# The overflow decision of the mixture-of-experts stage: the row count at which all engines take the dense fallback instead of the slot-based expert path

A Trainium2 kernel in raw Bass, reviewed for correctness before it was run.

## The reference

~~~python
import numpy as np
import jax
import jax.numpy as jnp
def _softmax(x, axis=-1):
    return jax.nn.softmax(x, axis=axis)
def _gelu(x):
    return jax.nn.gelu(x, approximate=True)
def _silu(x):
    return jax.nn.silu(x)
def _sigmoid(x):
    return jax.nn.sigmoid(x)
def _layernorm(x, axis=-1, eps=1e-05):
    m = jnp.mean(x, axis=axis, keepdims=True)
    v = jnp.var(x, axis=axis, keepdims=True)
    return (x - m) / jnp.sqrt(v + eps)
def _scatter_add(tgt, idx, src, axis=0):
    return tgt.at[idx].add(src)
def _segment_sum(src, seg, n):
    return jax.ops.segment_sum(src, seg, n)
kernel_name = 'mk_adaln_d1_jaxref_r8_470208'
def setup_inputs(seed: int=0):
    np.random.seed(seed)
    _w = jnp.asarray
    def _L0_attn_setup():
        import jax, jax.numpy as jnp
        import numpy as np
        EPS = 1e-08
        C_RGLRU = 8.0
        def rmsnorm(x, w):
            rms = jnp.sqrt(jnp.mean(x * x, axis=-1, keepdims=True) + EPS)
            return w * (x / rms)
        def causal_depthwise_conv(x, conv_w, conv_b):
            K = conv_w.shape[0]
            S = x.shape[1]
            xp = jnp.pad(x, ((0, 0), (K - 1, 0), (0, 0)))
            y = sum((conv_w[k] * xp[:, k:k + S, :] for k in range(K)))
            return y + conv_b
        def rg_lru(x, ga_W, ga_b, gx_W, gx_b, a_param):
            r = jax.nn.sigmoid(x @ ga_W + ga_b)
            i = jax.nn.sigmoid(x @ gx_W + gx_b)
            log_a = -C_RGLRU * jax.nn.softplus(a_param) * r
            a = jnp.exp(log_a)
            mult = jnp.sqrt(-jnp.expm1(2.0 * log_a))
            b = mult * (i * x)
            def combine(c1, c2):
                a1, b1 = c1
                a2, b2 = c2
                return (a1 * a2, a2 * b1 + b2)
            _, h = jax.lax.associative_scan(combine, (a, b), axis=1)
            return h
        D, H, F, K, B, S = (256, 256, 768, 4, 2, 256)
        key = jax.random.key(seed)
        ks = jax.random.split(key, 16)
        def lin(k, fan_in, shape):
            return jax.random.normal(k, shape, jnp.float32) * fan_in ** (-0.5)
        return {'x': jax.random.normal(ks[0], (B, S, D), jnp.float32), 'norm1_w': jnp.ones((D,), jnp.float32), 'left_W': lin(ks[1], D, (D, H)), 'left_b': jnp.zeros((H,), jnp.float32), 'right_W': lin(ks[2], D, (D, H)), 'right_b': jnp.zeros((H,), jnp.float32), 'conv_w': lin(ks[3], K, (K, H)), 'conv_b': jnp.zeros((H,), jnp.float32), 'ga_W': lin(ks[4], H, (H, H)), 'ga_b': jnp.zeros((H,), jnp.float32), 'gx_W': lin(ks[5], H, (H, H)), 'gx_b': jnp.zeros((H,), jnp.float32), 'a_param': jax.random.uniform(ks[6], (H,), jnp.float32, 0.5, 3.0), 'out_W': lin(ks[7], H, (H, D)), 'out_b': jnp.zeros((D,), jnp.float32), 'norm2_w': jnp.ones((D,), jnp.float32), 'up1_W': lin(ks[8], D, (D, F)), 'up1_b': jnp.zeros((F,), jnp.float32), 'up2_W': lin(ks[9], D, (D, F)), 'up2_b': jnp.zeros((F,), jnp.float32), 'down_W': lin(ks[10], F, (F, D)), 'down_b': jnp.zeros((D,), jnp.float32)}
    _L0_attn_in = _L0_attn_setup()
    def _L0_ffn_setup():
        import jax, jax.numpy as jnp
        import numpy as np
        B, S, H, F, E = (4, 256, 256, 1024, 8)
        TOP_K = 2
        def _moe_forward(hidden_states, gate_w, w1, b1, w2, b2):
            b, s, h = hidden_states.shape
            tokens = hidden_states.reshape(-1, h)
            T = tokens.shape[0]
            router_logits = tokens @ gate_w
            router_probs = jax.nn.softmax(router_logits, axis=-1)
            top_w, top_idx = jax.lax.top_k(router_probs, TOP_K)
            top_w = top_w / jnp.sum(top_w, axis=-1, keepdims=True)
            cw = jnp.zeros((T, E), dtype=tokens.dtype)
            cw = cw.at[jnp.arange(T)[:, None], top_idx].add(top_w)
            combined = jnp.zeros((T, h), dtype=tokens.dtype)
            for e in range(E):
                hmid = jax.nn.gelu(tokens @ w1[e] + b1[e], approximate=False)
                out_e = hmid @ w2[e] + b2[e]
                combined = combined + cw[:, e:e + 1] * out_e
            return combined.reshape(b, s, h) + hidden_states
        key = jax.random.key(seed)
        ks = jax.random.split(key, 7)
        scale = 0.02
        return {'hidden_states': jax.random.normal(ks[0], (B, S, H), dtype=jnp.float32), 'gate_w': jax.random.normal(ks[1], (H, E), dtype=jnp.float32) * scale, 'w1': jax.random.normal(ks[2], (E, H, F), dtype=jnp.float32) * scale, 'b1': jnp.zeros((E, F), dtype=jnp.float32), 'w2': jax.random.normal(ks[3], (E, F, H), dtype=jnp.float32) * scale, 'b2': jnp.zeros((E, H), dtype=jnp.float32)}
    _L0_ffn_in = _L0_ffn_setup()
    _L0_c = _w((lambda *s: np.random.randn(*s).astype(np.float32) * 0.05)(4, 256))
    _L0_wmod = _w((lambda *s: np.random.randn(*s).astype(np.float32) * 0.05)(256, 6 * 256) * 256 ** (-0.5))
    _d = {'L0_attn_x': _L0_attn_in['x'], 'L0_attn_norm1_w': _L0_attn_in['norm1_w'], 'L0_attn_left_W': _L0_attn_in['left_W'], 'L0_attn_left_b': _L0_attn_in['left_b'], 'L0_attn_right_W': _L0_attn_in['right_W'], 'L0_attn_right_b': _L0_attn_in['right_b'], 'L0_attn_conv_w': _L0_attn_in['conv_w'], 'L0_attn_conv_b': _L0_attn_in['conv_b'], 'L0_attn_ga_W': _L0_attn_in['ga_W'], 'L0_attn_ga_b': _L0_attn_in['ga_b'], 'L0_attn_gx_W': _L0_attn_in['gx_W'], 'L0_attn_gx_b': _L0_attn_in['gx_b'], 'L0_attn_a_param': _L0_attn_in['a_param'], 'L0_attn_out_W': _L0_attn_in['out_W'], 'L0_attn_out_b': _L0_attn_in['out_b'], 'L0_attn_norm2_w': _L0_attn_in['norm2_w'], 'L0_attn_up1_W': _L0_attn_in['up1_W'], 'L0_attn_up1_b': _L0_attn_in['up1_b'], 'L0_attn_up2_W': _L0_attn_in['up2_W'], 'L0_attn_up2_b': _L0_attn_in['up2_b'], 'L0_attn_down_W': _L0_attn_in['down_W'], 'L0_attn_down_b': _L0_attn_in['down_b'], 'L0_ffn_gate_w': _L0_ffn_in['gate_w'], 'L0_ffn_w1': _L0_ffn_in['w1'], 'L0_ffn_b1': _L0_ffn_in['b1'], 'L0_ffn_w2': _L0_ffn_in['w2'], 'L0_ffn_b2': _L0_ffn_in['b2'], 'L0_c': _L0_c, 'L0_wmod': _L0_wmod}
    _x0 = _d['L0_attn_x']
    _d['L0_attn_x'] = jax.random.normal(jax.random.fold_in(jax.random.key(seed), 1), (4, 256, 256), dtype=_x0.dtype)
    del _x0
    return _d
def reference(L0_attn_x, L0_attn_norm1_w, L0_attn_left_W, L0_attn_left_b, L0_attn_right_W, L0_attn_right_b, L0_attn_conv_w, L0_attn_conv_b, L0_attn_ga_W, L0_attn_ga_b, L0_attn_gx_W, L0_attn_gx_b, L0_attn_a_param, L0_attn_out_W, L0_attn_out_b, L0_attn_norm2_w, L0_attn_up1_W, L0_attn_up1_b, L0_attn_up2_W, L0_attn_up2_b, L0_attn_down_W, L0_attn_down_b, L0_ffn_gate_w, L0_ffn_w1, L0_ffn_b1, L0_ffn_w2, L0_ffn_b2, L0_c, L0_wmod):
    def _L0_attn_ref(x, norm1_w, left_W, left_b, right_W, right_b, conv_w, conv_b, ga_W, ga_b, gx_W, gx_b, a_param, out_W, out_b, norm2_w, up1_W, up1_b, up2_W, up2_b, down_W, down_b):
        import jax, jax.numpy as jnp
        import numpy as np
        EPS = 1e-08
        C_RGLRU = 8.0
        def rmsnorm(x, w):
            rms = jnp.sqrt(jnp.mean(x * x, axis=-1, keepdims=True) + EPS)
            return w * (x / rms)
        def causal_depthwise_conv(x, conv_w, conv_b):
            K = conv_w.shape[0]
            S = x.shape[1]
            xp = jnp.pad(x, ((0, 0), (K - 1, 0), (0, 0)))
            y = sum((conv_w[k] * xp[:, k:k + S, :] for k in range(K)))
            return y + conv_b
        def rg_lru(x, ga_W, ga_b, gx_W, gx_b, a_param):
            r = jax.nn.sigmoid(x @ ga_W + ga_b)
            i = jax.nn.sigmoid(x @ gx_W + gx_b)
            log_a = -C_RGLRU * jax.nn.softplus(a_param) * r
            a = jnp.exp(log_a)
            mult = jnp.sqrt(-jnp.expm1(2.0 * log_a))
            b = mult * (i * x)
            def combine(c1, c2):
                a1, b1 = c1
                a2, b2 = c2
                return (a1 * a2, a2 * b1 + b2)
            _, h = jax.lax.associative_scan(combine, (a, b), axis=1)
            return h
        gelu = lambda t: jax.nn.gelu(t, approximate=False)
        xn = rmsnorm(x, norm1_w)
        left = gelu(xn @ left_W + left_b)
        right = rg_lru(causal_depthwise_conv(xn @ right_W + right_b, conv_w, conv_b), ga_W, ga_b, gx_W, gx_b, a_param)
        x1 = left * right @ out_W + out_b + x
        x1n = rmsnorm(x1, norm2_w)
        mlp = gelu(x1n @ up1_W + up1_b) * (x1n @ up2_W + up2_b) @ down_W + down_b
        return mlp + x1
    def _L0_ffn_ref(hidden_states, gate_w, w1, b1, w2, b2):
        import jax, jax.numpy as jnp
        import numpy as np
        B, S, H, F, E = (4, 256, 256, 1024, 8)
        TOP_K = 2
        def _moe_forward(hidden_states, gate_w, w1, b1, w2, b2):
            b, s, h = hidden_states.shape
            tokens = hidden_states.reshape(-1, h)
            T = tokens.shape[0]
            router_logits = tokens @ gate_w
            router_probs = jax.nn.softmax(router_logits, axis=-1)
            top_w, top_idx = jax.lax.top_k(router_probs, TOP_K)
            top_w = top_w / jnp.sum(top_w, axis=-1, keepdims=True)
            cw = jnp.zeros((T, E), dtype=tokens.dtype)
            cw = cw.at[jnp.arange(T)[:, None], top_idx].add(top_w)
            combined = jnp.zeros((T, h), dtype=tokens.dtype)
            for e in range(E):
                hmid = jax.nn.gelu(tokens @ w1[e] + b1[e], approximate=False)
                out_e = hmid @ w2[e] + b2[e]
                combined = combined + cw[:, e:e + 1] * out_e
            return combined.reshape(b, s, h) + hidden_states
        return _moe_forward(hidden_states, gate_w, w1, b1, w2, b2)
    x = L0_attn_x
    mod = (_silu(L0_c) @ L0_wmod).reshape(L0_c.shape[0], 6, 1, -1)
    sa, ca, ga, sb, cb, gb = (mod[:, 0], mod[:, 1], mod[:, 2], mod[:, 3], mod[:, 4], mod[:, 5])
    ga = (2 * (ga >= 0) - 1) * jnp.maximum(jnp.abs(ga), 0.25)
    gb = (2 * (gb >= 0) - 1) * jnp.maximum(jnp.abs(gb), 0.25)
    h = _layernorm(x, axis=-1) * (1 + ca) + sa
    x = x + ga * _L0_attn_ref(h, L0_attn_norm1_w, L0_attn_left_W, L0_attn_left_b, L0_attn_right_W, L0_attn_right_b, L0_attn_conv_w, L0_attn_conv_b, L0_attn_ga_W, L0_attn_ga_b, L0_attn_gx_W, L0_attn_gx_b, L0_attn_a_param, L0_attn_out_W, L0_attn_out_b, L0_attn_norm2_w, L0_attn_up1_W, L0_attn_up1_b, L0_attn_up2_W, L0_attn_up2_b, L0_attn_down_W, L0_attn_down_b)
    h = _layernorm(x, axis=-1) * (1 + cb) + sb
    x = x + gb * _L0_ffn_ref(h, L0_ffn_gate_w, L0_ffn_w1, L0_ffn_b1, L0_ffn_w2, L0_ffn_b2)
    return x
_drawn_inputs = setup_inputs
def setup_inputs(seed=0):
    import zlib
    import numpy as np
    out = dict(_drawn_inputs(seed))
    spreads = {'L0_attn_norm1_w': (1.0, 0.2),
     'L0_attn_left_b': (0.0, 0.614),
     'L0_attn_right_b': (0.0, 0.53),
     'L0_attn_conv_b': (0.0, 0.563),
     'L0_attn_ga_b': (0.0, 0.8),
     'L0_attn_gx_b': (0.0, 0.8),
     'L0_attn_out_b': (0.0, 0.1),
     'L0_attn_norm2_w': (1.0, 0.2),
     'L0_attn_up1_b': (0.0, 0.437),
     'L0_attn_up2_b': (0.0, 0.464),
     'L0_attn_down_b': (0.0, 0.335),
     'L0_ffn_b1': (0.0, 0.8),
     'L0_ffn_b2': (0.0, 0.478)}
    factors = {'L0_attn_ga_W': 6.829, 'L0_attn_a_param': 8.0, 'L0_ffn_w1': 3.099, 'L0_ffn_w2': 2.89}
    for name, (base, spread) in spreads.items():
        noise = np.random.default_rng([zlib.crc32(name.encode()), seed]).standard_normal(out[name].shape)
        drawn = base * np.exp(spread * noise) if base else spread * noise
        out[name] = jnp.asarray(drawn.astype(out[name].dtype))
    for name, factor in factors.items():
        out[name] = (out[name] * factor).astype(out[name].dtype)
    return out
~~~

## The kernel before

This version passed the check below.

Parts that the change does not touch are left out, as marked.

~~~python
from contextlib import ExitStack
import concourse.bass as bass
from concourse import mybir
ALU = mybir.AluOpType
ACT = mybir.ActivationFunctionType
F32 = mybir.dt.float32
F32R = mybir.dt.float32r
I32 = mybir.dt.int32
P = 128
HT = 512
CAP = 320
class Order:
    def __init__(self):
        self.filled, self.drained, self.at, self.next = [0] * 8, [0] * 8, {}, 0
    def take(self, key, drains=1, bank=None):
        b = self.next if bank is None else bank
        self.next = (b + 1) % 8
        self.filled[b] += 1
        self.at[key] = (b, self.filled[b], self.drained[b])
        self.drained[b] += drains
    def loop(self, key, bank):
        self.at[key] = (bank, self.filled[bank], self.drained[bank])
# ... lines 23 to 33 left out
def adaln_block(nc, I, out):
    B, S, D = I["L0_attn_x"].shape
    H = I["L0_attn_left_W"].shape[1]
    F = I["L0_attn_up1_W"].shape[1]
    _, E = I["L0_ffn_gate_w"].shape
    FE = I["L0_ffn_w1"].shape[2]
    T = B * S
    NH = T // HT
    TT = T // P
    TH = HT // P
    BH = HT // S
    KD, KH, KF, KE = D // P, H // P, F // P, FE // P
    TAPS = I["L0_attn_conv_w"].shape[0]
    PAD = TAPS - 1
    assert KD == 2 and KH == KD and KF == 6 and NH == 2 and BH == 2 and E == 8 and KE == 8
    EPACK = KD * FE
# ... lines 50 to 105 left out
    with ctx:
        sem = lambda n: ctx.enter_context(nc.semaphore(n))
        bank = [ctx.enter_context(nc.psum_tensor(f"bank{b}", [P, HT], F32)) for b in range(8)]
# ... lines 109 to 144 left out
        slot_base = new("slot_base", [E])
        overflow = new("overflow", [1], I32)
        slot_a, slot_b = new("slot_a", [TT], I32), new("slot_b", [TT], I32)
        b1_own = new("b1_own", [2, KE])
# ... lines 149 to 157 left out
        EB = EPACK * 4
        first = [("right", H), ("left", H), ("ga", H), ("gx", H), ("out", D)]
        NA = len(first) * KD * D
        o_wa = top[0]
        wa_hi, wa_lo = new("wa_hi", [len(first), KD, D], F32R), new("wa_lo", [len(first), KD, D], F32R)
        NM = KD * F
# ... lines 164 to 172 left out
        TB = KD * T * 4
# ... lines 174 to 180 left out
        HB = HT * 4
# ... lines 182 to 208 left out
        y_a, y_b = at("y_a", o_r1 + TB, [TT, D]), at("y_b", o_r1 + 2 * TB, [TT, D])
        CB4 = CAP * 4
        own_hi = at("own_hi", o_r1 + 3 * TB, [KE, CAP], F32R)
        own_lo = at("own_lo", o_r1 + 3 * TB + KE * CB4, [KE, CAP], F32R)
        assert 3 * TB + 2 * KE * CB4 <= 2 * KF * T * 4
        ST = (CAP + P - 1) // P
        LAST = CAP - (ST - 1) * P
        own_raw = at("own_raw", o_t, [4, CAP])
        o_c = o_t + 4 * CB4
        xe_hi = [at(f"xe_hi{s}", o_c + 2 * s * CB4, [KD, CAP], F32R) for s in range(2)]
        xe_lo = [at(f"xe_lo{s}", o_c + (4 + 2 * s) * CB4, [KD, CAP], F32R) for s in range(2)]
        xe_tok = [at(f"xe_tok{s}", o_c + 8 * CB4 + s * ST * D * 4, [ST, D]) for s in range(2)]
        assert 12 * CB4 + 2 * ST * D * 4 <= 12 * HB and 2 * ST * D * 4 <= 4 * BH * (S + PAD) * 4
# ... lines 222 to 229 left out
        SA, CA, GA, SB, CB, GB = range(6)
# ... lines 231 to 256 left out
        consts2_done, sel_done = sem("consts2_done"), sem("sel_done")
        h2_tok_done, overflow_done, slots_done = sem("h2_tok_done"), sem("overflow_done"), sem("slots_done")
        rest_done, weights_done = sem("rest_done"), sem("weights_done")
        rows_filled, a_scattered, b_scattered = sem("rows_filled"), sem("a_scattered"), sem("b_scattered")
# ... lines 261 to 281 left out
        x_rows = nc.dram_tensor("x_rows", (E * CAP, D), F32, kind="Internal").ap()
        y_rows = nc.dram_tensor("y_rows", (E * CAP, D), F32, kind="Internal").ap()
        whole = (ST - 1) * P
        fills = (E * CAP + T - 1) // T
        def overflowed(engine):
            engine.wait_ge(overflow_done, 1)
            return engine.value_load(overflow[0:1, 0:1], min_val=0, max_val=1)
        block = ctx.enter_context(nc.Block())
        @block.sync
        def _(sp):
# ... lines 292 to 320 left out
            xr = I["L0_attn_x"].rearrange("b s d -> (b s) d")
            for first_row in range(0, E * CAP, T):
                n = min(T, E * CAP - first_row)
                sp.dma_start(x_rows[first_row:first_row + n], xr[0:n]).then_inc(rows_filled, 16)
            sp.wait_ge(rows_filled, 16 * fills)
            ov = overflowed(sp)
            with sp.If(ov == 0):
                def rows_of(buf, e):
                    r = buf.rearrange("(e c) d -> e c d", c=CAP)[bass.ds(e, 1)]
                    return (r[:, 0:whole].rearrange("e (k p) d -> p (e k) d", p=P), r[:, whole:].rearrange("e c d -> c e d"))
                def load_x(e, s):
# ... lines 332 to 380 left out
        def _(pe):
# ... lines 382 to 599 left out
            def expert(i, s, last):
# ... lines 601 to 605 left out
                for f in range(KE):
                    b, _, need = order.at[("s1", f % 4)]
                    pe.wait_ge(drained[b], e * (KE // 4) + need + f // 4)
                    for c in range(KD):
                        for t, (l, r) in enumerate(three([w[s][:, c, f * P:(f + 1) * P] for w in (w1_hi, w1_lo)], (xe_hi[s][:, c, :], xe_lo[s][:, c, :]))):
                            ins = nc.tensor.matmul(bank[b][:, 0:CAP], l, r, start=(c == 0 and t == 0), stop=(c == KD - 1 and t == 2))
                    end(ins, b)
                if not last:
# ... lines 614 to 642 left out
        def _(act):
# ... lines 644 to 804 left out
            def x_hi(e, s):
                for dt in range(KD):
                    b, base, _ = order.at[("rest", dt)]
                    act.wait_ge(filled[b], e + base + 1)
                    nc.scalar.activation(xe_hi[s][:, dt, :], bank[b][:, 0:CAP], ACT.Copy).then_inc(xe_hi_done, 1)
            def expert(i, s, last):
                e = i * 2 + s
                nc.scalar.activation(b1_own[:, s, :], b1c[:, bass.ds(e * KE, KE)], ACT.Copy).then_inc(bias_done, 1)
                act.wait_ge(bias_done, e + 1)
                for f in range(KE):
                    b, base, _ = order.at[("s1", f % 4)]
                    act.wait_ge(filled[b], e * (KE // 4) + base + f // 4 + 1)
                    if f >= 4:
                        act.wait_ge(own_lo_done, e * KE + f - 3)
                    nc.scalar.activation(own_raw[:, f % 4, :], bank[b][:, 0:CAP], ACT.Gelu, bias=b1_own[:, s, f:f + 1]).then_inc(drained[b], 1)
                    if f == 3 and not last:
                        act.wait_ge(raw1_in, e * 16 + 32)
# ... lines 822 to 837 left out
        def _(dve):
# ... lines 839 to 851 left out
            for e in range(E):
                slot_base_ready = st.mark(nc.vector.memset(slot_base[:, e:e + 1], float(e * CAP + 1)))
            dve.sem_inc(g_free, 4)
            for s in range(2):
                dve.sem_inc(y_out[s], 32)
            def ln_stats(tile):
# ... lines 858 to 862 left out
                last.then_inc(mv_done, 1)
            def ln_apply(tile, dst, n, empties=None):
                hf = (n - 1) % NH
                dve.wait_ge(std_done, n)
# ... lines 867 to 885 left out
            until_drained("mod")
            st.mark(nc.vector.tensor_scalar(mod[:, 2 * CA:2 * CA + 2, :], mod[:, 2 * CA:2 * CA + 2, :], 1.0, None, ALU.add))
            scales = st.mark(nc.vector.tensor_scalar(mod[:, 2 * CB:2 * CB + 2, :], mod[:, 2 * CB:2 * CB + 2, :], 1.0, None, ALU.add))
            ln_apply(x_tiles(1), xhat, 2).then_inc(xhat_done, 1)
            st.need(scales)
            def modulate(key, hf, scale, shift):
                for dt in range(KD):
                    b, ps = full((key, hf, dt))
                    for q in range(BH):
                        bb = hf * BH + q
                        nc.vector.tensor_scalar(hT[:, dt, bb * S:(bb + 1) * S], ps[:, q * S:(q + 1) * S],
                                                M(scale, dt, bb), M(shift, dt, bb), ALU.mult, ALU.add).then_inc(drained[b], 1)
            modulate("xh", 0, CA, SA)
            modulate("xh", 1, CA, SA)
            def rms_inverse(key, hf, n):
                until_drained(key)
                nc.vector.reciprocal(rinv[:, hf, :], rms[:, hf, :]).then_inc(rinv_done, 1)
            def rms_apply(key, hf, src, w):
                b, ps = full(key)
                for dt in range(KD):
                    until_drained((src[0], hf, dt), src[1])
                for dt in range(KD):
                    ins = nc.vector.scalar_tensor_tensor(out=xn[:, dt, hs[hf]], in0=hT[:, dt, hs[hf]], scalar=C(w, dt), in1=ps[:],
                                                         op0=ALU.mult, op1=ALU.mult)
                    ins.then_inc(drained[b], 1)
                until_drained(key, 2)
            def rms_lo(key, hf, n):
                b, _, _ = order.at[key]
                for dt in range(KD):
                    dve.wait_ge(n_hi_done, KD * (n - 1) + dt + 1)
                    ins = nc.vector.tensor_tensor(n_lo[:, dt, hs[hf]], xn[:, dt, hs[hf]], n_hi[:, dt, hs[hf]].bitcast(F32), ALU.subtract)
                    ins.then_inc(n_lo_done, 1)
            until_drained("vec")
            st.link(nc.vector.tensor_tensor(lru[:, 0, :], cols[:, row["right_b"]:row["right_b"] + KH],
                                            cols[:, row["conv_w"] + PAD * KH:row["conv_w"] + TAPS * KH], ALU.mult))
            nc.vector.tensor_tensor(lru[:, 7, :], lru[:, 0, :], cols[:, row["conv_b"]:row["conv_b"] + KH], ALU.add).then_inc(lru_done, 1)
            rms_inverse(("ms", 0), 0, 1)
            rms_inverse(("ms", 1), 1, 2)
            rms_apply(("rb", 0), 0, ("xh", 2), "norm1_w")
            rms_lo(("rb", 0), 0, 1)
            b, ps = full("b1")
            nc.vector.tensor_copy(b1c[:], ps[:, 0:E * KE]).then_inc(drained[b], 1)
            def bounded(g, s1, s2):
                st.mark(nc.vector.tensor_scalar(s1, g, 0.0, 2.0, ALU.is_ge, ALU.mult))
                st.link(nc.vector.tensor_scalar(s2, g, -1.0, None, ALU.mult))
                st.link(nc.vector.tensor_tensor(s2, s2, g, ALU.max))
                st.link(nc.vector.tensor_scalar(s2, s2, 0.25, None, ALU.max))
                st.link(nc.vector.scalar_tensor_tensor(out=g, in0=s1, scalar=-1.0, in1=s2, op0=ALU.add, op1=ALU.mult))
            for g in range(2):
                b, ps = full(("gb", g))
                nc.vector.tensor_copy(gbb[:, 2 * g:2 * g + 2, :], ps[:].rearrange("p (b d) -> p b d", b=2)).then_inc(drained[b], 1)
            until_drained(("gb", 0))
            until_drained(("gb", 1))
            for g in range(B):
                bounded(gbb[:, g, :], tmp[:, 6, 0:D], tmp[:, 7, 0:D])
            for which in (GA, GB):
                bounded(mod[:, 2 * which:2 * which + 2, :], small[:, 8:16].rearrange("p (k b) -> p k b", k=2),
                        small[:, 16:24].rearrange("p (k b) -> p k b", k=2))
            def conv(n):
                hf, m = n // KH, n % KH
                until_drained(("right", hf, m), 2)
                for k in range(PAD):
                    ins = nc.vector.scalar_tensor_tensor(
                        out=u[:, m, hs[hf]].rearrange("p (b s) -> p b s", b=BH), in0=rbuf[:, n, :, k:k + S],
                        scalar=C("conv_w", k * KH + m), in1=u[:, m, hs[hf]].rearrange("p (b s) -> p b s", b=BH),
                        op0=ALU.mult, op1=ALU.add)
                    if k < PAD - 1:
                        st.link(ins)
                ins.then_inc(conv_done, 1)
            st.need(pads)
            for n in range(NH * KH):
                conv(n)
                if n == 1:
                    rms_apply(("rb", 1), 1, ("xh", 2), "norm1_w")
                    rms_lo(("rb", 1), 1, 2)
            a_par = cols[:, row["a_param"]:row["a_param"] + KH]
            st.link(nc.vector.tensor_scalar(lru[:, 0, :], a_par, -1.0, None, ALU.mult))
            nc.vector.tensor_tensor(lru[:, 1, :], lru[:, 0, :], a_par, ALU.min).then_inc(abs_done, 1)
            dve.wait_ge(abs_done, 2)
            st.link(nc.vector.tensor_scalar(lru[:, 2, :], lru[:, 1, :], 2.0, None, ALU.add))
            st.link(nc.vector.reciprocal(lru[:, 2, :], lru[:, 2, :]))
            st.link(nc.vector.tensor_tensor(lru[:, 2, :], lru[:, 2, :], lru[:, 1, :], ALU.mult))
            st.link(nc.vector.tensor_tensor(lru[:, 3, :], lru[:, 2, :], lru[:, 2, :], ALU.mult))
            SERIES = 9
            st.link(nc.vector.tensor_scalar(lru[:, 4, :], lru[:, 3, :], 1.0 / (2 * SERIES + 1), None, ALU.mult))
            for k in range(SERIES - 1, 0, -1):
                st.link(nc.vector.scalar_tensor_tensor(out=lru[:, 4, :], in0=lru[:, 4, :], scalar=1.0 / (2 * k + 1), in1=lru[:, 3, :],
                                                       op0=ALU.add, op1=ALU.mult))
            st.link(nc.vector.scalar_tensor_tensor(out=lru[:, 4, :], in0=lru[:, 4, :], scalar=1.0, in1=lru[:, 2, :], op0=ALU.add, op1=ALU.mult))
            st.link(nc.vector.tensor_scalar(lru[:, 3, :], a_par, 0.0, 0.5, ALU.max, ALU.mult))
            st.link(nc.vector.tensor_tensor(lru[:, 3, :], lru[:, 3, :], lru[:, 4, :], ALU.add))
            st.link(nc.vector.tensor_scalar(lru[:, 5, :], lru[:, 3, :], -16.0, None, ALU.mult))
            nc.vector.tensor_scalar(lru[:, 6, :], lru[:, 3, :], 8.0, None, ALU.mult).then_inc(lru_done, 1)
            dve.wait_ge(u_lo_done, NH * KH)
            def u_of(k):
                return u[:, k % KH, hs[k // KH]]
            for k in range(4):
                until_drained(("gate", k // KH, k % KH, 1))
                iu = st.mark(nc.vector.tensor_tensor(u_of(k), u_of(k), tmp[:, 4 + k, :], ALU.mult))
            st.need(iu)
            for k in range(4):
                dve.wait_ge(root_out, k + 1)
                st.link(nc.vector.scalar_tensor_tensor(out=tmp[:, k, :], in0=tmp[:, 8 + k, :], scalar=1.0, in1=tmp[:, k, :],
                                                       op0=ALU.add, op1=ALU.mult))
                st.link(nc.vector.tensor_tensor(u_of(k), u_of(k), tmp[:, k, :], ALU.mult))
                for q in range(BH):
                    uq = u_of(k)[:, q * S:(q + 1) * S]
                    last = st.mark(nc.vector.tensor_tensor_scan(uq, tmp[:, 8 + k, q * S:(q + 1) * S], uq, 0.0, ALU.mult, ALU.add))
                st.need(last)
                until_drained(("left", k // KH, k % KH))
                nc.vector.tensor_tensor(u_of(k), gel[:, k % KH, hs[k // KH]], u_of(k), ALU.mult).then_inc(y_done, 1)
            for hf in range(NH):
                for dt in range(KD):
                    b, ps = full(("out", hf, dt))
                    nc.vector.scalar_tensor_tensor(out=hT[:, dt, hs[hf]], in0=ps[:], scalar=C("out_b", dt), in1=hT[:, dt, hs[hf]],
                                                   op0=ALU.add, op1=ALU.add).then_inc(drained[b], 1)
            for hf in range(NH):
                rms_inverse(("ms2", hf), hf, hf + 3)
            for hf in range(NH):
                rms_apply(("rb2", hf), hf, ("out", 1), "norm2_w")
                rms_lo(("rb2", hf), hf, hf + 3)
            for n in range(NH * KF):
                hf, m = n // KF, n % KF
                until_drained(("up1", hf, m))
                b, ps = full(("up2", hf, m))
                if n >= 4:
                    dve.wait_ge(v_lo_done, n - 3)
                nc.vector.scalar_tensor_tensor(out=tmp[:, 4 + n % 4, :], in0=ps[:], scalar=C("up2_b", m), in1=tmp[:, n % 4, :],
                                               op0=ALU.add, op1=ALU.mult).then_inc(drained[b], 1)
            until_drained(("xr", 1, 1))
            for hf in range(NH):
                for dt in range(KD):
                    b, ps = full(("down", hf, dt))
                    nc.vector.scalar_tensor_tensor(out=tmp[:, 8 + dt, :], in0=ps[:], scalar=C("down_b", dt), in1=hT[:, dt, hs[hf]],
                                                   op0=ALU.add, op1=ALU.add).then_inc(drained[b], 1)
                    until_drained(("down", hf, dt))
                    for q in range(BH):
                        bb = hf * BH + q
                        xs = xT[:, dt, bb * S:(bb + 1) * S]
                        ins = nc.vector.scalar_tensor_tensor(out=xs, in0=tmp[:, 8 + dt, q * S:(q + 1) * S], scalar=M(GA, dt, bb), in1=xs,
                                                             op0=ALU.mult, op1=ALU.add)
                        ins.then_inc(x2_done if q else x2_half, 1)
            def x2_tiles(hf):
                out_ = []
                for p in range(2):
                    b, ps = full(("x2t", hf, p))
                    out_ += [(hf * TH + 2 * p + q, ps[:, q * D:(q + 1) * D]) for q in range(2)]
                return out_
            for hf in range(NH):
                tiles = x2_tiles(hf)
                ln_stats(tiles)
                ln_apply(tiles, xhat2, hf + 3, [order.at[("x2t", hf, p)][0] for p in range(2)])
                dve.wait_ge(drained[order.at[("x2t", hf, 1)][0]], order.at[("x2t", hf, 1)][2] + 1)
                dve.sem_inc(xhat_done, 1)
            for hf in range(NH):
                modulate("xh2", hf, CB, SB)
            b, ps = full("logits")
            lg = ps[:, 0:TT * E].rearrange("p (t e) -> p t e", e=E)
            big = small[:, 24:24 + TT]
            nc.vector.tensor_reduce(big, lg, mybir.AxisListType.X, ALU.max).then_inc(drained[b], 1)
            until_drained("logits")
            nc.vector.tensor_tensor(rt[:, 0, :, :], lg, big.rearrange("p (t e) -> p t e", e=1).to_broadcast([P, TT, E]), ALU.subtract).then_inc(drained[b], 1)
            dve.wait_ge(exp_done, 1)
            pe_ = rt[:, 1, :, :]
            mine = pe_.rearrange("p t (e o) -> p t e o", o=1).to_broadcast([P, TT, E, E])
            other = pe_.rearrange("p t (o e) -> p t o e", o=1).to_broadcast([P, TT, E, E])
            beats = tmp[:, 0, :].rearrange("p (t e o) -> p t e o", t=TT, e=E)
            ties = tmp[:, 1, :].rearrange("p (t e o) -> p t e o", t=TT, e=E)
            st.mark(nc.vector.tensor_tensor(beats, other, mine, ALU.is_gt))
            st.link(nc.vector.tensor_tensor(ties, other, mine, ALU.is_equal))
            dve.wait_ge(ident_done, 3)
            st.link(nc.vector.tensor_tensor(ties, ties, before[:].rearrange("p (t e) o -> p t e o", t=1).to_broadcast([P, TT, E, E]), ALU.mult))
            st.link(nc.vector.tensor_tensor(beats, beats, ties, ALU.add))
            rank = rt[:, 2, :, :]
            st.link(nc.vector.tensor_reduce(rank, beats, mybir.AxisListType.X, ALU.add))
            sel = rt[:, 6, :, :]
            nc.vector.tensor_scalar(sel, rank, 2.0, None, ALU.is_lt).then_inc(sel_done, 1)
            dve.wait_ge(sel_done, 1)
            st.link(nc.vector.tensor_tensor(rt[:, 3, :, :], sel, pe_, ALU.mult))
            st.link(nc.vector.tensor_reduce(big, rt[:, 3, :, :], mybir.AxisListType.X, ALU.add))
            st.link(nc.vector.reciprocal(big, big))
            nc.vector.tensor_tensor(rt[:, 5, :, :], rt[:, 3, :, :], big.rearrange("p (t e) -> p t e", e=1).to_broadcast([P, TT, E]), ALU.mult).then_inc(top_done, 1)
            b, ps = full("places")
            most = small[:, 32:33]
            st.link(nc.vector.tensor_reduce(most, ps[:, TT * E:(TT + 1) * E], mybir.AxisListType.X, ALU.max))
            nc.vector.tensor_scalar(overflow[:], most, float(CAP), None, ALU.is_gt).then_inc(overflow_done, 1)
            slot = rt[:, 7, :, :]
            st.need(slot_base_ready)
            nc.vector.tensor_tensor(slot, ps[:, 0:TT * E].rearrange("p (t e) -> p t e", e=E),
                                    slot_base[:].rearrange("p (t e) -> p t e", t=1).to_broadcast([P, TT, E]), ALU.add).then_inc(drained[b], 1)
            until_drained("places")
            st.link(nc.vector.tensor_tensor(slot, slot, sel, ALU.mult))
            high, both = small[:, 40:40 + TT], small[:, 48:48 + TT]
            st.mark(nc.vector.tensor_reduce(high, slot, mybir.AxisListType.X, ALU.max))
            st.link(nc.vector.tensor_reduce(both, slot, mybir.AxisListType.X, ALU.add))
            nc.vector.scalar_tensor_tensor(out=slot_a[:], in0=both, scalar=-1.0, in1=high, op0=ALU.add, op1=ALU.subtract).then_inc(slots_done, 1)
            nc.vector.tensor_scalar(slot_b[:], high, -1.0, None, ALU.add).then_inc(slots_done, 1)
            is_b = rt[:, 8, :, :]
            high_all = high.rearrange("p (t e) -> p t e", e=1).to_broadcast([P, TT, E])
            st.link(nc.vector.tensor_tensor(is_b, slot, high_all, ALU.is_equal))
            st.link(nc.vector.tensor_tensor(is_b, is_b, rt[:, 5, :, :], ALU.mult))
            st.link(nc.vector.tensor_reduce(w_b[:], is_b, mybir.AxisListType.X, ALU.add))
            st.link(nc.vector.tensor_tensor(is_b, slot, high_all, ALU.is_lt))
            st.link(nc.vector.tensor_tensor(is_b, is_b, rt[:, 5, :, :], ALU.mult))
            weights = st.mark(nc.vector.tensor_reduce(w_a[:], is_b, mybir.AxisListType.X, ALU.add))
            for g in range(2):
                b, ps = full(f"cwT{g}")
                nc.vector.tensor_copy(cwT[0:E, hs[g]], ps[0:E, :]).then_inc(drained[b], 1)
            for p in range(TT // 2):
                b, ps = full(("b2", p))
                until_drained(("h2t", p))
                for k in range(2):
                    until_drained(("x2t", k, 1), 2)
                pair = lambda x: x[:, 2 * p:2 * p + 2, :]
                g = gbb[:, 2 * p * P // S:2 * p * P // S + 1, :].to_broadcast([P, 2, D])
                part = xhat2[:, 2 * (p % 2):2 * (p % 2) + 2, :]
                nc.vector.tensor_tensor(part, ps[:].rearrange("p (q d) -> p q d", q=2), pair(h2_tok), ALU.add).then_inc(drained[b], 1)
                until_drained(("b2", p))
                st.link(nc.vector.tensor_tensor(part, part, g, ALU.mult))
                nc.vector.tensor_tensor(pair(x2_tok), pair(x2_tok), part, ALU.add).then_inc(rest_done, 1)
            dve.wait_ge(rest_done, TT // 2)
            st.need(weights)
            ov = overflowed(dve)
            with dve.If(ov == 0):
                def x_lo(e, s):
                    for dt in range(KD):
                        b, base, _ = order.at[("rest", dt)]
                        dve.wait_ge(xe_hi_done, e * KD + dt + 1)
                        nc.vector.tensor_tensor(xe_lo[s][:, dt, :], bank[b][:, 0:CAP], xe_hi[s][:, dt, :].bitcast(F32), ALU.subtract).then_inc(xe_lo_done, 1)
                def expert(i, s, last):
                    e = i * 2 + s
                    for f in range(KE):
                        b, _, before_ = order.at[("s1", f % 4)]
                        dve.wait_ge(drained[b], e * (KE // 4) + before_ + f // 4 + 1)
                        nc.vector.tensor_copy(own_hi[:, f, :], own_raw[:, f % 4, :]).then_inc(own_hi_done, 1)
                        dve.wait_ge(own_hi_done, e * KE + f + 1)
                        nc.vector.tensor_tensor(own_lo[:, f, :], own_raw[:, f % 4, :], own_hi[:, f, :].bitcast(F32), ALU.subtract).then_inc(own_lo_done, 1)
                    if not last:
                        x_lo(e + 1, 1 - s)
                    dve.wait_ge(y_out[s], i * 32 + 32)
                    for k in range(ST):
                        n = P if k < ST - 1 else LAST
                        b, base, _ = order.at[("rest", 2 + k % 2)]
                        dve.wait_ge(filled[b], e * (1 if k % 2 else 2) + base + k // 2 + 1)
                        nc.vector.tensor_copy(y_tok[s][0:n, k, :], bank[b][0:n, 0:D]).then_inc(drained[b], 1)
                    for j, per in ((2, 2), (3, 1)):
                        b, _, before_ = order.at[("rest", j)]
                        dve.wait_ge(drained[b], e * per + before_ + per)
                    dve.sem_inc(y_made, 1)
                x_lo(0, 0)
                with dve.Fori(0, E // 2 - 1) as i:
                    expert(i, 0, False)
                    expert(i, 1, False)
                expert(E // 2 - 1, 0, False)
                expert(E // 2 - 1, 1, True)
                for y, w, gathered in ((y_a, w_a, a_gathered), (y_b, w_b, b_gathered)):
                    for t in range(TT):
                        dve.wait_ge(gathered[t], 16)
                        st.link(nc.vector.scalar_tensor_tensor(out=y[:, t, :], in0=y[:, t, :], scalar=w[:, t:t + 1],
                                                               in1=gbb[:, t * P // S, :], op0=ALU.mult, op1=ALU.mult))
                        if y is y_a:
                            last = st.mark(nc.vector.tensor_tensor(x2_tok[:, t, :], x2_tok[:, t, :], y[:, t, :], ALU.add))
                        else:
                            nc.vector.tensor_tensor(y[:, t, :], x2_tok[:, t, :], y[:, t, :], ALU.add).then_inc(acc_done, 1)
                    st.need(last)
            with dve.Else():
                zeros = nc.vector.memset(acc[:], 0.0)
                zeros.then_inc(acc_turn, 1)
                for hf in range(NH):
                    for dt in range(KD):
                        dve.wait_ge(h2_hi, hf * KD + dt + 1)
                        nc.vector.tensor_tensor(n_lo[:, dt, hs[hf]], hT[:, dt, hs[hf]], n_hi[:, dt, hs[hf]].bitcast(F32), ALU.subtract).then_inc(h2_lo, 1)
                with dve.Fori(0, E) as e:
                    for n in range(NH * KE):
                        hf, f = n // KE, n % KE
                        dve.wait_ge(eg_hi_done, e * NH * KE + n + 1)
                        nc.vector.tensor_tensor(g_lo[:, f, hs[hf]], g_raw[:, n % 4, :], g_hi[:, f, hs[hf]].bitcast(F32), ALU.subtract).then_inc(eg_lo_done, 1)
                        dve.wait_ge(eg_lo_done, e * NH * KE + n + 1)
                        dve.sem_inc(g_free, 1)
                    for t8 in range(TT):
                        b, base, before_ = order.at[("rest", t8 % 4)]
                        dve.wait_ge(filled[b], e * (TT // 4) + base + t8 // 4 + 1)
                        dve.wait_ge(acc_turn, e * TT + 1)
                        nc.vector.scalar_tensor_tensor(out=acc[:, t8, :], in0=bank[b][:, 0:D], scalar=rt[:, 5, t8, bass.ds(e, 1)],
                                                       in1=acc[:, t8, :], op0=ALU.mult, op1=ALU.add).then_inc(drained[b], 1)
                        dve.wait_ge(drained[b], e * (TT // 4) + before_ + t8 // 4 + 1)
                        dve.sem_inc(acc_turn, 1)
                for t in range(TT):
                    st.link(nc.vector.tensor_tensor(acc[:, t, :], acc[:, t, :], gbb[:, t * P // S, :], ALU.mult))
                    nc.vector.tensor_tensor(acc[:, t, :], acc[:, t, :], x2_tok[:, t, :], ALU.add).then_inc(acc_done, 1)
        @block.gpsimd
        def _(pool):
            hs = [slice(h * HT, (h + 1) * HT) for h in range(NH)]
            nc.gpsimd.memset(ident[:], 0.0).then_inc(ident_done, 1)
            pool.wait_ge(ident_done, 1)
            nc.gpsimd.affine_select(out=ident[:], in_=ident[:], compare_op=ALU.not_equal, fill=1.0, base=0,
                                    pattern=[[-1, P]], channel_multiplier=1).then_inc(ident_done, 1)
            nc.gpsimd.memset(all_ones[:], 1.0).then_inc(consts2_done, 1)
            nc.gpsimd.memset(earlier[:], 1.0).then_inc(consts2_done, 1)
            pool.wait_ge(consts2_done, 2)
            nc.gpsimd.affine_select(out=earlier[:], in_=earlier[:], compare_op=ALU.is_gt, fill=0.0, base=0,
                                    pattern=[[1, P]], channel_multiplier=-1).then_inc(consts2_done, 1)
            nc.gpsimd.memset(before[:], 1.0).then_inc(pool_step, 1)
            pool.wait_ge(pool_step, 1)
            nc.gpsimd.affine_select(out=before[:], in_=before[:], compare_op=ALU.is_gt, fill=0.0, base=0,
                                    pattern=[[1, E], [-1, E]], channel_multiplier=0).then_inc(ident_done, 1)
            def until_drained(key, times=1):
                b, _, before_ = order.at[key]
                pool.wait_ge(drained[b], before_ + times)
            def lo(dst, whole, hi, done):
                nc.gpsimd.tensor_tensor(dst, whole, hi.bitcast(F32), ALU.subtract).then_inc(done, 1)
            def a_lo(n):
                pool.wait_ge(wa_hi_done, n + 1)
                lo(wa_lo[:, n], raw_a[:, n], wa_hi[:, n], wa_lo_done)
            def m_lo(n, done):
                pool.wait_ge(wm_hi_done, done)
                lo(wm_lo[:, n], raw_m[:, n], wm_hi[:, n], wm_lo_done)
            a_lo(0)
            a_lo(1)
            for n in range(NH * KH):
                hf, m = n // KH, n % KH
                if n == 2:
                    a_lo(2)
                    a_lo(3)
                pool.wait_ge(u_hi_done, n + 1)
                lo(u_lo[:, m, hs[hf]], u[:, m, hs[hf]], u_hi[:, m, hs[hf]], u_lo_done)
            a_lo(4)
            m_lo(2, 1)
            m_lo(0, 2)
            m_lo(1, 3)
            for n in range(NH * KH):
                hf, m = n // KH, n % KH
                pool.wait_ge(y_hi_done, n + 1)
                lo(y_lo[:, m, hs[hf]], u[:, m, hs[hf]], y_hi[:, m, hs[hf]], y_lo_done)
            for n in range(NH * KF):
                hf, m = n // KF, n % KF
                pool.wait_ge(v_hi_done, n + 1)
                lo(v_lo[:, m, hs[hf]], tmp[:, 4 + n % 4, :], v_hi[:, m, hs[hf]], v_lo_done)
            def w_lo(e, s, which):
                if which == 1:
                    pool.wait_ge(w1_hi_done, e + 1)
                    lo(w1_lo[s][:], e_raw1[:].rearrange("p (k n) -> p k n", k=KD), w1_hi[s][:], w1_lo_done)
                else:
                    pool.wait_ge(w2_hi_done, e + 1)
                    lo(w2_lo[s][:], e_raw2[:].rearrange("p (k n) -> p k n", k=KE), w2_hi[s][:], w2_lo_done)
            w_lo(0, 0, 1)
            ov = overflowed(pool)
            with pool.If(ov == 0):
                def scatter(t, rows_, slots, done):
                    nc.gpsimd.indirect_dma_start(rows_, bass.IndirectOffsetOnAxis(ap=slots[:, t:t + 1], axis=0), h2_tok[:, t, :], None).then_inc(done, 16)
                def gather(t, y, rows_, slots, done):
                    nc.gpsimd.indirect_dma_start(y[:, t, :], None, rows_, bass.IndirectOffsetOnAxis(ap=slots[:, t:t + 1], axis=0)).then_inc(done, 16)
                pool.wait_ge(rows_filled, 16 * fills)
                pool.wait_ge(slots_done, 1)
                for t in range(TT):
                    until_drained(("h2t", t // 2))
                    scatter(t, x_rows[0:(E - 1) * CAP], slot_a, a_scattered)
                pool.wait_ge(slots_done, 2)
                pool.wait_ge(a_scattered, 16 * TT)
                for t in range(TT):
                    scatter(t, x_rows, slot_b, b_scattered)
                w_lo(0, 0, 2)
                def expert(i, s):
                    w_lo(i * 2 + s + 1, 1 - s, 1)
                    w_lo(i * 2 + s + 1, 1 - s, 2)
                with pool.Fori(0, E // 2 - 1) as i:
# ... lines 1252 to 1256 left out
                for t in range(TT):
                    gather(t, y_a, y_rows[0:(E - 1) * CAP], slot_a, a_gathered[t])
                pool.wait_ge(y_out[1], 32 * (E // 2 + 1))
                for t in range(TT):
# ... lines 1261 to 1268 left out
_OUT_SHAPE = (4, 256, 256)
def kernel(**inputs):
# ... lines 1271 to 1275 left out
    for name, a in inputs.items():
        a = np.ascontiguousarray(a)
        arrays[f"in_{name}"] = a
        aps[name] = nc.dram_tensor(f"in_{name}", a.shape, mybir.dt.from_np(a.dtype), kind="ExternalInput").ap()
    out = nc.dram_tensor("out_x", _OUT_SHAPE, F32, kind="ExternalOutput").ap()
# ... lines 1281 to 1283 left out
~~~

## The change

The router counts how many tokens each expert receives and writes one flag, which every engine loads to choose between two ways of running the experts. One way scatters tokens into `CAP`-row buffers per expert and gathers the results; the other runs every expert over all tokens and accumulates with the routing weights. The flag is now raised when the largest count exceeds 250 rows. Batches above that figure go through the dense branch, which computes the same output without any capacity limit.

~~~diff
--- before.py
+++ after.py
@@ -1067,9 +1067,9 @@
             nc.vector.tensor_tensor(rt[:, 5, :, :], rt[:, 3, :, :], big.rearrange("p (t e) -> p t e", e=1).to_broadcast([P, TT, E]), ALU.mult).then_inc(top_done, 1)
             b, ps = full("places")
             most = small[:, 32:33]
             st.link(nc.vector.tensor_reduce(most, ps[:, TT * E:(TT + 1) * E], mybir.AxisListType.X, ALU.max))
-            nc.vector.tensor_scalar(overflow[:], most, float(CAP), None, ALU.is_gt).then_inc(overflow_done, 1)
+            nc.vector.tensor_scalar(overflow[:], most, 250.0, None, ALU.is_gt).then_inc(overflow_done, 1)
             slot = rt[:, 7, :, :]
             st.need(slot_base_ready)
             nc.vector.tensor_tensor(slot, ps[:, 0:TT * E].rearrange("p (t e) -> p t e", e=E),
                                     slot_base[:].rearrange("p (t e) -> p t e", t=1).to_broadcast([P, TT, E]), ALU.add).then_inc(drained[b], 1)
~~~

## The check

The check is the build for the chip, then a run in the instruction-level simulator with its race detector on. The run must end, and the outputs must be finite and agree with the reference within bounds. The ways it can end:

A. it passes
B. a data race: two accesses to the same memory (SBUF, PSUM or DRAM) that nothing orders, a PSUM bank conflict among them
C. a semaphore race: a wait that different increments can meet, or an increment or clear that is not ordered with a wait and can change what the wait sees
D. deadlock or hang: instructions wait on each other for ever, whether the build finds the cycle, the simulator stops, or the run times out
E. NaN or inf turns up in an output or on the way
F. wrong values: finite, but they differ from the reference by more than the check allows
G. a read of memory that was never written or still holds another tile's data, or an access out of bounds
H. the build refuses the kernel: no space, an operand or instruction that the hardware rules do not allow, or a check of the builder such as low-precision accumulation
I. the chip stops the program with an error

## The review, before the run

**What the constant does.** There are T = 4·256 = 1024 tokens with two experts each, so 2048 assignments over E = 8 experts, a mean of 256. By pigeonhole the largest count is at least 256. `tensor_scalar(overflow[:], most, 250.0, None, ALU.is_gt)` therefore writes 1 for any input without rank errors. The `ov == 0` branch becomes dead and every engine takes its `Else`. The earlier limit, `float(CAP)` = 320, very likely sent the checked input down the slot path. The real question is whether the dense branch is correct.

**Agreement of engines.** Each engine reads the flag through `overflowed`, which waits `overflow_done >= 1` and loads `overflow[0:1, 0:1]` with bounds 0 and 1. One instruction writes the flag, once, so the engines cannot diverge. dtype and shape are unchanged, and both branches were already built, so the builder sees only a different immediate.

**Capacity safety.** A limit below `CAP` can only move work away from the 320-row buffers. The slot path cannot overrun. The slot arithmetic still runs, but no scatter uses it.

**`acc`.** VectorE clears it and increments `acc_turn` to 1. Trip e waits `acc_turn >= e * TT + 1`, and each t8 adds one after waiting on its own `drained[b]`. At the start of trip e the value is 1 + 8e, which meets the wait exactly. The accumulate chain on each row is ordered by this and by the `drained` wait.

**`rest` banks.** t8 uses bank t8 % 4, two fills per bank per expert. The waits are `e * 2 + base + t8 // 4 + 1` for filled and the matching count for drained. These are consistent over eight trips, provided TensorE fills in the same order.

**`g_raw`, `g_lo`.** `g_free` starts at 4 and gains one per slice, after `eg_lo_done` reaches `e * 16 + n + 1`. That is a four-slot ring for 16 slices per expert. VectorE rewrites `g_lo` for expert e+1 only after all eight `filled` waits of expert e, so TensorE has finished reading it.

**`n_lo`.** It is rewritten after `h2_hi` reaches 1..4. Its earlier readers, the up projections, have been waited on through `full(("up2", ...))` and `until_drained(("up1", ...))`.

**Overlaid SBUF.** The dense buffers share space with earlier phases. VectorE enters after `rest_done >= TT // 2`, after the down projection's `full`, and after the transposes. Expert matmuls need `h2_lo`, which VectorE produces inside the branch, so ScalarE cannot overwrite `tmp` early through the matmul results. Placement of `acc`, `g_hi` and `g_lo` is not shown.

**DRAM.** SyncE fills `x_rows` and waits `16 * fills` before branching, so no fill stays in flight. Nothing reads `y_rows` in the dense branch.

**Numerics.** Row weights are `rt[:, 5, t8, e]`, zero for unselected experts. The b2 term and residual are already in `x2_tok` as `(b2 + h2_tok) * g`. The tail computes `acc * gbb + x2_tok`, which is the reference formula. The lo parts are differences of raw and hi, as in the slot path. `acc` is zeroed before the first add, so no NaN enters there.

**Least trust.** The unshown `Else` bodies of SyncE, TensorE, ScalarE and GpSimd deserve it. They must continue from shared prefetches such as `w_lo(0, 0, 1)` with the right counts, and guard the reuse of `g_hi` and the weight slots. If the check had only exercised the slot path, a missing wait there would now surface as a race or a hang. All visible dense-side counts close, and the branch is a full second implementation rather than a stub. The larger simulated work is about 1024/320 = 3.2 times the expert columns, which should not exhaust a run.

Chances: A 74%, B 8%, C 3%, D 5%, E 1%, F 4%, G 3%, H 1%, I 1%.

Forecast: A

## The result

The version deadlocked.

~~~text
DeadlockException: Deadlock detected!
simulate(): machine quiescent with 17 timeline(s) still parked — deadlock:
  core 0 I-297: parked on SemWait { wait: SyncWait { sync_type: semaphore, id: 237, ant_name: Some("acc_done"), wait_mode: sem_ge_imm, wait_value: Some(4), wait_reg: None }, receive_overhead_ns: 0 }
  core 0 I-3783: parked on SemWait { wait: SyncWait { sync_type: semaphore, id: 235, ant_name: Some("dve_step"), wait_mode: sem_ge_imm, wait_value: Some(143), wait_reg: None }, receive_overhead_ns: 7 }
  core 0 I-3784: parked on DeviceAcquire { device: Engine { engine: DVE, component: WAIT_STAGE }, role: OTHER, parts: DeviceParts { mask: 65535, mode: 0 } }
  core 0 I-3786: parked on DeviceAcquire { device: Engine { engine: DVE, component: WAIT_STAGE }, role: OTHER, parts: DeviceParts { mask: 65535, mode: 0 } }
  core 0 I-3787: parked on DeviceAcquire { device: Engine { engine: DVE, component: WAIT_STAGE }, role: OTHER, parts: DeviceParts { mask: 65535, mode: 0 } }
  core 0 I-3789: parked on DeviceAcquire { device: Engine { engine: DVE, component: WAIT_STAGE }, role: OTHER, parts: DeviceParts { mask: 65535, mode: 0 } }
  core 0 I-3790: parked on DeviceAcquire { device: Engine { engine: DVE, component: WAIT_STAGE }, role: OTHER, parts: DeviceParts { mask: 65535, mode: 0 } }
  core 0 I-3792: parked on DeviceAcquire { device: Engine { engine: DVE, component: WAIT_STAGE }, role: OTHER, parts: DeviceParts { mask: 65535, mode: 0 } }
  core 0 I-3793: parked on DeviceAcquire { device: Engine { engine: DVE, component: WAIT_STAGE }, role: OTHER, parts: DeviceParts { mask: 65535, mode: 0 } }
  core 0 I-3795: parked on DeviceAcquire { device: Engine { engine: DVE, component: WAIT_STAGE }, role: OTHER, parts: DeviceParts { mask: 65535, mode: 0 } }
  core 0 I-3801: parked on DeviceAcquire { device: Engine { engine: DVE, component: ISSUE_QUEUE }, role: OTHER, parts: DeviceParts { mask: 65535, mode: 0 } }
  core 0 I-4051: parked on SemWait { wait: SyncWait { sync_type: semaphore, id: 97, ant_name: Some("barrier_Pool_Activation_PE_DVE_SP_release"), wait_mode: sem_ge_imm, wait_value: Some(1), wait_reg: None }, receive_overhead_ns: 4 }
  core 0 I-4053: parked on SemWait { wait: SyncWait { sync_type: semaphore, id: 97, ant_name: Some("barrier_Pool_Activation_PE_DVE_SP_release"), wait_mode: sem_ge_imm, wait_value: Some(1), wait_reg: None }, receive_overhead_ns: 12 }
  core 0 I-4059: parked on SemWait { wait: SyncWait { sync_type: semaphore, id: 96, ant_name: Some("barrier_Pool_Activation_PE_DVE_SP_ga
~~~

## The repair

A later version passed the same check. Against the failing version:

~~~diff
--- before.py
+++ after.py
@@ -1099,18 +1099,19 @@
                 pair = lambda x: x[:, 2 * p:2 * p + 2, :]
                 g = gbb[:, 2 * p * P // S:2 * p * P // S + 1, :].to_broadcast([P, 2, D])
                 part = xhat2[:, 2 * (p % 2):2 * (p % 2) + 2, :]
                 nc.vector.tensor_tensor(part, ps[:].rearrange("p (q d) -> p q d", q=2), pair(h2_tok), ALU.add).then_inc(drained[b], 1)
                 until_drained(("b2", p))
                 st.link(nc.vector.tensor_tensor(part, part, g, ALU.mult))
                 nc.vector.tensor_tensor(pair(x2_tok), pair(x2_tok), part, ALU.add).then_inc(rest_done, 1)
             dve.wait_ge(rest_done, TT // 2)
             st.need(weights)
+            at_branch = st.n
             ov = overflowed(dve)
             with dve.If(ov == 0):
                 def x_lo(e, s):
                     for dt in range(KD):
                         b, base, _ = order.at[("rest", dt)]
                         dve.wait_ge(xe_hi_done, e * KD + dt + 1)
                         nc.vector.tensor_tensor(xe_lo[s][:, dt, :], bank[b][:, 0:CAP], xe_hi[s][:, dt, :].bitcast(F32), ALU.subtract).then_inc(xe_lo_done, 1)
                 def expert(i, s, last):
                     e = i * 2 + s
@@ -1143,20 +1144,20 @@
                         dve.wait_ge(gathered[t], 16)
                         st.link(nc.vector.scalar_tensor_tensor(out=y[:, t, :], in0=y[:, t, :], scalar=w[:, t:t + 1],
                                                                in1=gbb[:, t * P // S, :], op0=ALU.mult, op1=ALU.mult))
                         if y is y_a:
                             last = st.mark(nc.vector.tensor_tensor(x2_tok[:, t, :], x2_tok[:, t, :], y[:, t, :], ALU.add))
                         else:
                             nc.vector.tensor_tensor(y[:, t, :], x2_tok[:, t, :], y[:, t, :], ALU.add).then_inc(acc_done, 1)
                     st.need(last)
             with dve.Else():
-                zeros = nc.vector.memset(acc[:], 0.0)
-                zeros.then_inc(acc_turn, 1)
+                st.n = at_branch
+                nc.vector.memset(acc[:], 0.0).then_inc(acc_turn, 1)
                 for hf in range(NH):
                     for dt in range(KD):
                         dve.wait_ge(h2_hi, hf * KD + dt + 1)
                         nc.vector.tensor_tensor(n_lo[:, dt, hs[hf]], hT[:, dt, hs[hf]], n_hi[:, dt, hs[hf]].bitcast(F32), ALU.subtract).then_inc(h2_lo, 1)
                 with dve.Fori(0, E) as e:
                     for n in range(NH * KE):
                         hf, f = n // KE, n % KE
                         dve.wait_ge(eg_hi_done, e * NH * KE + n + 1)
                         nc.vector.tensor_tensor(g_lo[:, f, hs[hf]], g_raw[:, n % 4, :], g_hi[:, f, hs[hf]].bitcast(F32), ALU.subtract).then_inc(eg_lo_done, 1)
~~~

## Which parts matter

Each of these was run through the same check:

- only the part of the repair at lines 1108 to 1108 (from `ov = overflowed(dve)`) of the failing version: deadlocked, as before

## Why

**What the change does.** There are 1024 tokens with two experts each, so 2048 assignments fall on 8 experts. The largest count is then at least 256, and `most > 250.0` is always true. Every engine therefore takes its `Else`. The new constant does not itself hold the fault; it makes a faulty branch run.

**The fault.** VectorE orders its own dependent steps with `st.mark`, `st.link` and `st.need`. The class is in lines left out. The repair's `st.n` and the tool's `dve_step` point to what it keeps: a count in Python, matched by a semaphore that each marked instruction raises. The count advances whenever a mark or a link is traced, and both bodies are traced one after the other, `If` first.

The `If` body ends with the two gather loops. For `y_a` each of 8 trips has one `st.link` and one `st.mark`, which is 16. For `y_b` each has one `st.link`, which is 8. So `st.n` is 24 higher when the `Else` body is traced. At run time those 24 increments never happen.

**The hang.** The first `st.link` in the `Else` is in its last loop:

`st.link(nc.vector.tensor_tensor(acc[:, t, :], acc[:, t, :], gbb[:, t * P // S, :], ALU.mult))`

With N marks before the branch, its wait value is N + 24 + 1, while the semaphore can reach only N + 1. The tool's parked wait is `dve_step` at 143, which would give N = 118 and a reachable value of 119. The printed lines before the branch give 109 marks, so 9 would have to be in left-out lines. The semaphore's value at the stop is not printed.

In code order, the waiter is what follows that link. The instructions that would supply the missing increments come earlier, in the `If` body that was skipped. No engine holds them; nothing will ever run them.

The rest follows. The add behind the link carries `.then_inc(acc_done, 1)` and cannot run, so I-297 stays parked on `acc_done` at 4. The later VectorE instructions are parked on DVE `WAIT_STAGE` and `ISSUE_QUEUE`. Further timelines are parked on a barrier of all five engines.

**Why the earlier version passed.** With `float(CAP)` as the limit the same mismatch was already traced. It did no harm if `ov` was 0 on the checked input: the `If` body comes first in the trace, so its own numbers are right, and no VectorE code follows the `Else`. That the flag was 0 there is inferred from the pass.

**The repair.** `at_branch = st.n` saves the count and `st.n = at_branch` restores it at the top of the `Else`. The first link then waits for N + 1, which its own instruction supplies. The run with only the save deadlocked as before, which is expected, since a saved value that nothing uses changes no instruction. By reading, the restore of that value is what removes the hang.

Folding `zeros` into one line emits the same memset with the same increment and by reading has nothing to do with it; it was not run apart. The repair leaves 250.0 in place, so the dense branch really ran and passed. This is a cure and does not merely silence the check. Going back to `float(CAP)` would pass, as the earlier version did, but would leave the fault in the unused branch.

## On a chip

Yes: a wait for a semaphore value that no executed instruction can bring about would stall VectorE for ever and end in a timeout. This rests on the code and on the Trainium skill's page "Debugging Trainium Hangs", which names unsatisfiable semaphore waits as a cause of kernel-level hangs; no run on a chip is shown.

## The review in hindsight

The review rightly derived from 2048 / 8 = 256 that every engine now takes the `Else`, and rightly asked whether that branch is correct. It went wrong at "All visible dense-side counts close". It had counted `acc_turn`, `g_free` and the `rest` banks, but never the step count behind `st.link`.

It read the last loop only as arithmetic: "The tail computes `acc * gbb + x2_tok`, which is the reference formula." It said nothing of that loop's `st.link`.

The printed code was enough for suspicion. `weights = st.mark(...)` followed by `st.need(weights)` suggests that a mark returns a position fixed at trace time. The `If` body printed just above holds 24 more marks and links, and nothing resets the count at `dve.Else()`. Asking which value the first link of the `Else` waits for, and who supplies it when the `If` is skipped, gives the deadlock.

The review also placed its least trust in the unshown `Else` bodies of the other engines, while the fault stood in VectorE's printed one.

## What to carry to other kernels

When a counter kept in Python hands out semaphore wait values, both sides of a run-time branch advance it but only one side raises the semaphore. Save the counter before the branch and restore it at the start of the other side; code after the branch also needs both sides to end on the same count. When a change makes a seldom-used branch run, recount every semaphore in it from the branch point, those hidden in helpers included, because a pass through the other branch says nothing about it.
